# A change to a kernel

A Trainium2 kernel in raw Bass. Each change is traced through the code before it is run; then its result is given, and at the end why.

## The inputs

From the reference program:

~~~python
kernel_name = 'mk_cond_resid_d4_seqx_r4_a94a6c'
~~~

The reference program's inputs, by name, type and shape:

~~~text
x: float32 [4, 512, 256]
cond_8: float32 [4, 8]
L0_cond_skill_gate: float32 [8, 256, 1024]
L0_cond_skill_up: float32 [8, 256, 1024]
L0_cond_skill_down: float32 [8, 1024, 256]
L0_cond_shared_gate: float32 [256, 1024]
L0_cond_shared_up: float32 [256, 1024]
L0_cond_shared_down: float32 [1024, 256]
L1_cond_W_up: float32 [8, 512, 256]
L1_cond_b_up: float32 [8, 512]
L1_cond_W_gate: float32 [8, 512, 256]
L1_cond_b_gate: float32 [8, 512]
L1_cond_W_down: float32 [8, 256, 512]
L1_cond_b_down: float32 [8, 256]
L2_cond_weight: float32 [8, 256, 256]
L2_cond_mask: float32 [256, 256]
L2_cond_bias: float32 [256]
L3_cond_W_base: float32 [256, 256]
L3_cond_b_base: float32 [256]
L3_cond_As: float32 [8, 16, 256]
L3_cond_Bs: float32 [8, 256, 16]
~~~

## The kernel

This version passes the check below. Parts that the changes do not touch are left out, as marked.

~~~python
import numpy as np
import concourse.bass as bass
from concourse import mybir
from contextlib import ExitStack
F32 = mybir.dt.float32
F32R = mybir.dt.float32r
I32 = mybir.dt.int32
U32 = mybir.dt.uint32
ALU = mybir.AluOpType
ACT = mybir.ActivationFunctionType
AX = mybir.AxisListType
P = 128
B, S, D = 4, 512, 256
# ... lines 14 to 17 left out
KD = D // P
NQ = S // P
MLP_CHUNKS = I0 // P
C1 = H1 // P
RAW_SLOTS = 3
W_SLOTS = 4
KIND = 2 * 3
# ... lines 25 to 27 left out
HALF = S // 2
PAIRED = {0: 0, 2: 6}
JOINT = 2
SHARED = 2
OWN = (SHARED + 2 * MLP_CHUNKS, SHARED + 2 * MLP_CHUNKS, 2 * MLP_CHUNKS, 2 * MLP_CHUNKS)
# ... lines 33 to 37 left out
PRODUCTS, COPIES, SUMS, PARTS = 7, 3, 4, 3
# ... lines 39 to 61 left out
CA_HI_AT = {7: 0, 15: 1}
# ... lines 63 to 125 left out
def raw_slot(j):
    return (j - 1) % RAW_SLOTS
def raw_landed(j):
    return 64 * ((j - 1) // RAW_SLOTS + (raw_slot(j) > 0))
SLOTS = [[i % 4 if i < UNIT_AT[0] else i % 2 for i in range(OWN[0])],
# ... lines 131 to 135 left out
    earlier = [(b2, i2) for b2, i2 in IN_ORDER[:IN_ORDER.index((b, i))] if SLOTS[b2][i2] == SLOTS[b][i]]
    return earlier[-1] if earlier else None
X_LAST = 4 * JOINT + KD
def build(nc, t):
    ctx = ExitStack()
    with ctx:
        def sb(name, shape, dt=F32):
            return ctx.enter_context(nc.sbuf_tensor(name, shape, dt))
        def sem(name):
            return ctx.enter_context(nc.semaphore(name))
        raw = sb("raw", [P, RAW_SLOTS, KIND, 2 * P])
        w_hi = sb("w_hi", [P, W_SLOTS, KIND, P], F32R)
        w_lo = sb("w_lo", [P, W_SLOTS, KIND, P], F32R)
        res_hi = sb("res_hi", [P, 2, KIND, P], F32R)
        res_lo = sb("res_lo", [P, 2, KIND, P], F32R)
        early = sb("early", [P, B * NQ * D])
        x_nat = early[:, :].rearrange("p (b q d) -> p b q d", b=B, q=NQ)
        w2_raw = early[:, :].rearrange("p (g k d) -> p g (k d)", g=E, k=KD)
        x_hi = sb("x_hi", [P, KD, B * S], F32R)
        x_lo = sb("x_lo", [P, KD, B * S], F32R)
# ... lines 156 to 208 left out
        ident = sb("ident", [P, P])
# ... lines 210 to 237 left out
        bank_a = [ctx.enter_context(nc.psum_tensor(f"bank_a{n}", [P, S], F32)) for n in range(2)]
        bank_b = [ctx.enter_context(nc.psum_tensor(f"bank_b{n}", [P, S], F32)) for n in range(2)]
        out0 = ctx.enter_context(nc.psum_tensor("out0", [P, KD, S], F32))
        tail = ctx.enter_context(nc.psum_tensor("tail", [P, KD, S], F32))
# ... lines 242 to 244 left out
        first_down_in = [sem(f"first_down_in{c}") for c in range(2)]
        x0_in = [sem(f"x0_in{k}") for k in range(KD)]
# ... lines 247 to 276 left out
        a_ready = sem("a_ready")
        b_ready = sem("b_ready")
# ... lines 279 to 287 left out
        tail_free = sem("tail_free")
# ... lines 289 to 291 left out
        x_hi_ready = sem("x_hi_ready")
# ... lines 293 to 300 left out
        weights_lo = sem("weights_lo")
        bias1_staged = sem("bias1_staged")
        mine_staged = sem("mine_staged")
        out_ready = sem("out_ready")
        warm_ready = sem("warm_ready")
        x0_turned = sem("x0_turned")
        x0_copied = sem("x0_copied")
# ... lines 308 to 314 stand in the diff
        bank0_done = sem("bank0_done")
        end_down = sem("end_down")
        end_hi = sem("end_hi")
        end_f = sem("end_f")
        end_lo = sem("end_lo")
        end_rows = sem("end_rows")
        t_step = sem("t_step")
# ... lines 322 to 335 left out
        xs_last = early[:, 0:KD * S].rearrange("p (k s) -> p k s", k=KD)
        out_last = early[:, KD * S:KD * S + NQ * D].rearrange("p (q d) -> p q d", q=NQ)
        xs_last_hi = w_hi[:, 0:2, :, :].rearrange("p s n m -> p (s n m)")[:, 0:KD * S].rearrange("p (k s) -> p k s", k=KD)
        xs_last_lo = w_lo[:, 0:2, :, :].rearrange("p s n m -> p (s n m)")[:, 0:KD * S].rearrange("p (k s) -> p k s", k=KD)
        ca_last_hi = w_hi[:, 0:2, :, :].rearrange("p s n m -> p (s n m)")[:, KD * S:KD * S + KD * D]
        ca_last_lo = w_lo[:, 0:2, :, :].rearrange("p s n m -> p (s n m)")[:, KD * S:KD * S + KD * D]
        def w1_chunk(b, c):
            if b <= JOINT:
                return tuple(w[:, c].rearrange("p n m -> p (n m)") for w in (w1_hi, w1_lo))
            return tuple(x[:, c // 2, (c % 2) * KIND * P:(c % 2 + 1) * KIND * P] for x in (x_hi, x_lo))
        sums_of = lambda b: tail if b % 2 else out0
        spare_of = lambda b: out0 if b % 2 else tail
        bank_x, bank_y = ({b: banks[pair_tile(b)] for b in PAIRED} for banks in (bank_a, bank_b))
# ... lines 349 to 355 left out
        out_pair = out_sb[:, :, :].rearrange("p (k q) d -> p k (q d)", k=KD)
        t_tiles = {0: (out_pair[:, 0], sums_flat, xs[:, 0], out_pair[:, 1]),
                   2: (out_pair[:, 0], sums_flat, c3[:, :], out_pair[:, 1])}
        def main_blocks(m):
            return slice(16 * (m % 2), 16 * (m % 2) + 4)
        def sum_blocks(m):
            return slice(16 * (m % 2) + 4, 16 * (m % 2) + 8)
        def down_blocks(b, m):
            place = 8 + 2 * ((m + (0 if b else 1)) % 3)
            return slice(place, place + 2)
        def combined(b, x, n):
            start = (n // 2 + (0 if b else JOINT)) * S
            return x[:, n % 2, start:start + S]
        def wait(eng, semaphore, value):
            if not (isinstance(value, int) and value <= 0):
                eng.wait_ge(semaphore, value)
        def batch_cols(b):
            return bass.ds(b * S, S)
        def skill_index(b, n):
            return arg_l[b:b + 1, n:n + 1].bitcast(I32)
        def opcode_index(b):
            return arg_l[b:b + 1, 0:1].bitcast(I32)
        weight_slots = [(res_hi, res_lo, 0), (res_hi, res_lo, 1), (w_hi, w_lo, 2), (w_hi, w_lo, 3), (w_hi, w_lo, 0), (w_hi, w_lo, 1)]
        def split_slots(b, i):
            hi, lo, n = weight_slots[SLOTS[b][i]]
            return hi[:, n], lo[:, n]
        def own_raw(b, i):
            j = piece_of("own", b, i)
            return raw[:, raw_slot(j), :, (i % 2) * P:(i % 2 + 1) * P]
        def pair_raw(b, m):
            c = FIRST_JOINT[b] + m
            j = piece_of("joint", b, c)
            return raw[:, raw_slot(j), :, (c % 2) * P:(c % 2 + 1) * P], raw_in[raw_slot(j)], raw_landed(j)
        @block.sync
        def _(sp):
            def load_piece(j, gate, up, down):
                slot, (kind, b, c) = raw_slot(j), PIECE_ORDER[j]
                if j >= RAW_SLOTS:
                    kind2, b2, c2 = PIECE_ORDER[j - RAW_SLOTS]
                    if kind2 == "own":
                        sp.wait_ge(split_lo, splits_done(b2, c2 + 1) + (j == RAW_SLOTS))
                    else:
                        sp.wait_ge(pair_w_lo, PARTS * (PAIRED[b2] + c2 + 1 - FIRST_JOINT[b2]) + 2)
                m = c if kind == "joint" or (b < JOINT and c < SHARED) else (c - (SHARED if b < JOINT else 0)) % MLP_CHUNKS
                cols = slice(m * P, (m + 2) * P)
                if j == 1:
                    return load_by_chunk(slot, m, gate, up, down)
                for n, w in ((0, gate), (2, up)):
                    sp.dma_start(raw[:, slot, n:n + 2, :],
                                 w.rearrange("(k p) i -> p k i", p=P)[:, :, cols]).then_inc(raw_in[slot], 16)
                for half_n in range(2):
                    sp.dma_start(raw[:, slot, 4:6, half_n * P:(half_n + 1) * P],
                                 down[(m + half_n) * P:(m + half_n + 1) * P, :]
                                 .rearrange("p (j d) -> p j d", j=KD)).then_inc(raw_in[slot], 16)
            def load_by_chunk(slot, m, gate, up, down):
                for c in range(2):
                    place, rows = slice(c * P, (c + 1) * P), slice((m + c) * P, (m + c + 1) * P)
                    for n, w in ((0, gate), (2, up)):
                        sp.dma_start(raw[:, slot, n:n + 2, place],
                                     w.rearrange("(k p) i -> p k i", p=P)[:, :, rows]).then_inc(skill_in[c], 16)
                    sp.dma_start(raw[:, slot, 4:6, place], down[rows, :].rearrange("p (j d) -> p j d", j=KD)).then_inc(skill_in[c], 16)
            shared = [t["L0_cond_shared_" + n] for n in ("gate", "up", "down")]
            skill = [t["L0_cond_skill_" + n] for n in ("gate", "up", "down")]
            def skill_rows(b, n):
                e = sp.value_load(skill_index(b, n), min_val=0, max_val=E - 1)
                return [w[bass.ds(e, 1)].rearrange("a r c -> (a r) c") for w in skill]
            def load_l1(e, raw1, name):
                w = t["L1_cond_" + name][bass.ds(e, 1)].rearrange("a (n j) (k q i) -> q j (a k) n i", j=32, q=4, i=32)
                for q in range(4):
                    sp.dma_start(raw1[32 * q:32 * (q + 1)].rearrange("j k (n i) -> j k n i", i=32), w[q])\
                        .then_inc(w1_in, 16)
            l1_weights = ((raw_gate1, "W_gate"), (raw_down1, "W_down"), (raw_up1, "W_up"))
            x_rows = t["x"].rearrange("b (q p) d -> b p q d", q=NQ)
            def load_x(b):
                blocks = t["x"][b].rearrange("(n j) (k q i) -> q j k n i", j=32, q=4, i=32)
# ... lines 431 to 442 stand in the diff
            def first_l1(n):
                sp.wait_ge(*((l3_turn, 2), (l3_lo, 1))[n % 2])
                load_l1(sp.value_load(opcode_index(0), min_val=0, max_val=E - 1), *l1_weights[n])
            def later_l1(b):
                sp.wait_ge(turn_f, 3 * C1 * b)
                e = sp.value_load(opcode_index(b), min_val=0, max_val=E - 1)
                for turned_x, (raw1, name) in enumerate(l1_weights[1:] + l1_weights[:1], start=1):
                    if b == 1 and turned_x > 1:
                        sp.wait_ge(x_turn, turned_x)
                    load_l1(e, raw1, name)
            sp.wait_ge(route_step, 2)
            for j, (kind, b, c) in enumerate(PIECE_ORDER):
# ... lines 455 to 457 left out
                if kind == "own" and own_skill >= 0 and own_skill % MLP_CHUNKS == 0:
                    rows = skill_rows(b, own_skill // MLP_CHUNKS)
                load_piece(j, *(rows if kind == "own" and own_skill >= 0 else shared))
# ... lines 461 to 468 left out
                if (kind, b, c) == ("own", 1, 6):
                    sp.wait_ge(turn_f, 3 * C1)
# ... lines 471 to 474 left out
            def store_tiles(b, place, tiles, rows_ready):
                sp.wait_ge(out_ready, rows_ready)
                sp.dma_start(t["out"][b].rearrange("(q p) d -> p q d", q=NQ)[:, tiles], place[:, tiles]).then_inc(last_stored, 16)
            store_tiles(JOINT, out_sb, slice(0, 2), 2 * JOINT + 1)
# ... lines 479 to 481 left out
            sp.wait_ge(last_stored, 96)
        @block.gpsimd
        def _(pool):
            nc.gpsimd.memset(ident[:, :], 0.0).then_inc(const_pool, 1)
# ... lines 486 to 489 left out
            def share(ins):
                share_steps[0] += 1
                ins.then_inc(share_step, 1)
# ... lines 493 to 506 left out
            for q in range(4):
                rows = slice(32 * q, 32 * (q + 1))
# ... lines 509 to 526 left out
            pool.wait_ge(x0_turned, KD)
# ... lines 528 to 539 left out
            def store(b):
                pool.wait_ge(out_ready, 2 * (b + 1))
                pool.dma_start(t["out"][b].rearrange("(q p) d -> p q d", q=NQ), out_sb[:, :, :]).then_inc(rows_moved, 16)
# ... lines 543 to 567 left out
        def _(act):
            def split(b, i):
# ... lines 570 to 572 left out
                else:
                    act.wait_ge(raw_in[raw_slot(j)], raw_landed(j))
# ... lines 575 to 589 left out
                nc.scalar.activation(split_slots(b, i)[0], own_raw(b, i), ACT.Copy).then_inc(split_hi, 1)
            def units_before(b):
                return sum(n for b2, n in UNITS.items() if b2 < b)
            def activate(b, n, func, bias=None):
                g = hiddens_before(b) + n
                act.wait_ge(a_ready, g + 1)
# ... lines 596 to 599 left out
                nc.scalar.activation(hid[:, tile_of(g)], bank_a[tile_of(g)][:, :], func, **kw).then_inc(act_ready, 1)
            def hidden_hi(b, n):
# ... lines 602 to 606 left out
                nc.scalar.activation(hid_hi[:, tile_of(g)], hid[:, tile_of(g)], ACT.Copy).then_inc(hid_hi_ready, 1)
            def l3_operand_hi():
                act.wait_ge(l3_in, 48)
                nc.scalar.activation(a3_hi[:, :], a3, ACT.Copy).then_inc(l3_hi, 1)
                act.wait_ge(l3_f, 1)
                for b in range(B):
                    nc.scalar.activation(b3_y_hi[:, b * D:(b + 1) * D], b3_t[:, :], ACT.Copy, scale=y_lora[:, b:b + 1]).then_inc(l3_hi, 1)
            def later_x_hi(b):
# ... lines 615 to 617 left out
                nc.scalar.activation(x_hi[:, :, b * S:(b + 1) * S], x_turned[b].rearrange("p (k s) -> p k s", k=KD), ACT.Copy)\
                    .then_inc(x_hi_ready, 1)
            def turn_chunk_hi(b, c):
                act.wait_ge(turn_f, 3 * (C1 * b + c + 1))
                nc.scalar.activation(w1_chunk(b, c)[0], turned_w, ACT.Copy).then_inc(turn_hi, 1)
# ... lines 623 to 633 left out
            def combined_hi(b, which):
                steps = 4 * (b // JOINT)
                for n, step in which:
                    act.wait_ge(t_step, steps + step)
                    nc.scalar.activation(combined(b, x_hi, n), t_tiles[b][n], ACT.Copy).then_inc(t_hi, 1)
# ... lines 639 to 646 left out
            def pair_down_hi(b, m):
                blocks, _, _ = pair_raw(b, m)
                wait(act, pair_down, 2 * (PAIRED[b] + m - 2))
                nc.scalar.activation(w_hi_blocks[:, down_blocks(b, m)], blocks[:, 4:6], ACT.Copy).then_inc(pair_w_hi, 1)
            def pair_gates_hi(b, m):
# ... lines 652 to 660 left out
                nc.scalar.activation(w_hi_blocks[:, main_blocks(m)], blocks[:, 0:4], ACT.Copy).then_inc(pair_w_hi, 1)
            def pair_sums_hi(b, m):
                act.wait_ge(pair_w_sum, SUMS * (PAIRED[b] + m + 1))
                nc.scalar.activation(w_hi_blocks[:, sum_blocks(m)], sums[:, :, :], ACT.Copy).then_inc(pair_w_hi, 1)
            def pair_hidden_hi(b, m, n):
# ... lines 666 to 670 left out
                full, hi, _ = pair_tiles[b][n]
                nc.scalar.activation(hi, full, ACT.Copy).then_inc(pair_hid_hi, 1)
            def pair_unit(b, m):
# ... lines 674 to 682 left out
                nc.scalar.activation(first_copy[b], bank_x[b][:, :], ACT.Copy).then_inc(pair_copy, 1)
# ... lines 684 to 699 left out
                nc.scalar.activation(low_sum, bank_x[b][:, :], ACT.Copy).then_inc(pair_copy, 1)
# ... lines 701 to 704 left out
                nc.scalar.activation(high_sum, bank_y[b][:, :], ACT.Copy).then_inc(pair_copy, 1)
# ... lines 706 to 720 left out
            def weights_split_hi(hi, whole, ready):
                act.wait_ge(*ready)
                nc.scalar.activation(hi[:, :], whole, ACT.Copy).then_inc(weights_hi, 1)
            def residual_hi(b, stage):
                if b - 1 in PAIRED and stage == 0:
                    act.wait_ge(pair_down, 2 * units_before(b))
                for k in range(KD):
                    act.wait_ge(xs_ready, 4 * (b - 1) + 2 * stage + k + 1)
                    nc.scalar.activation(xs_hi[:, k], xs[:, k], ACT.Copy).then_inc(xs_hi_ready, 1)
            def closing():
# ... lines 731 to 733 left out
                for m in range(2 * C1):
                    activate(b, OWN[b] + m, ACT.Silu, (bias1, bias1_last)[m // C1][:, m % C1:m % C1 + 1])
                    hidden_hi(b, OWN[b] + m)
                    if m == 0:
                        for k in range(KD):
                            act.wait_ge(xs_ready, X_LAST + k + 1)
                            nc.scalar.activation(xs_last_hi[:, k], xs_last[:, k], ACT.Copy).then_inc(xs_hi_ready, 1)
                    if m == C1:
                        for k in range(KD):
                            act.wait_ge(xs_ready, X_LAST + KD + k + 1)
                            nc.scalar.activation(xs_hi[:, k], xs[:, k], ACT.Copy).then_inc(xs_hi_ready, 1)
                for n in range(2 * KD):
                    k, h = n // 2, n % 2
                    act.wait_ge(end_f, n + 1)
                    nc.scalar.activation(xs_last_hi[:, k, h * HALF:(h + 1) * HALF], xs_last[:, k, h * HALF:(h + 1) * HALF],
                                         ACT.Copy).then_inc(end_hi, 1)
                for q in (1, 3):
                    act.wait_ge(out_ready, 2 * JOINT + 4 + q)
                    act.dma_start(t["out"][b].rearrange("(q p) d -> p q d", q=NQ)[:, q:q + 1], out_last[:, q:q + 1])\
                       .then_inc(last_stored, 16)
            def first_head():
                for i in range(UNIT_AT[0]):
                    activate(0, i, ACT.Gelu_apprx_tanh)
                    if i == 0:
                        hidden_hi(0, i)
                    if i + SPLIT_AHEAD <= UNIT_AT[0]:
                        split(0, i + SPLIT_AHEAD)
                    if i:
                        hidden_hi(0, i)
                    if 0 <= i - X0_COPY_AT < KD:
                        k = i - X0_COPY_AT
                        nc.scalar.activation(out_pair[:, k], tail[:, k, :], ACT.Copy).then_inc(x0_copied, 1)
                    if i == X1_HI_AT:
                        later_x_hi(1)
                    if i == L3_HI_AT:
                        l3_operand_hi()
                    if i in T_HI_AT:
                        combined_hi(0, T_HI_AT[i])
                    if i == MAIN_AT:
                        pair_main_hi(0, 0)
                    if i == SUMS_AT[0] + 1:
# ... lines 775 to 777 left out
            def second():
                b = 1
                for i in range(OWN[b]):
# ... lines 781 to 799 left out
                    if i in CA_HI_AT:
                        done = CA_HI_AT[i]
                        weights_split_hi(ca_hi, out0[:, 1, :], (tail_ready, tails_before(done) + product_of(done, "ca")))
# ... lines 803 to 828 left out
            def pair_rest():
                b = JOINT + 1
                for i in range(OWN[b]):
# ... lines 832 to 840 left out
                        residual_hi(b, 0)
                    if i == C_PLACE[b] + 1:
                        weights_split_hi(c3_hi, c3[:, :], (weights_f, b + 1))
                    if i == A_REST_SPLIT:
                        weights_split_hi(a2_hi, a2[:, :], (a2_step, A_STEPS * (b + 1)))
                    if i in REST_LO_AT:
                        turn_chunk_hi(b, REST_LO_AT[i])
# ... lines 848 to 866 stand in the diff
            for m in range(UNITS[0]):
                pair_unit(0, m)
            second()
            pair_head()
            for m in range(UNITS[JOINT]):
                pair_unit(JOINT, m)
# ... lines 873 to 875 left out
        def _(dve):
            def split(b, i):
                dve.wait_ge(split_hi, highs_done(b, i))
                hi, lo = split_slots(b, i)
                nc.vector.tensor_tensor(lo, own_raw(b, i), hi.bitcast(F32), ALU.subtract).then_inc(split_lo, 1)
            def hidden(b, n, weight=None, bias=None):
                g = hiddens_before(b) + n
                dve.wait_ge(act_ready, g + 1)
                dve.wait_ge(b_ready, g + 1)
                tile, bank = hid[:, tile_of(g)], bank_b[tile_of(g)][:, :]
                if bias is not None:
                    ins = nc.vector.scalar_tensor_tensor(tile, bank, bias, tile, ALU.add, ALU.mult)
                elif weight is not None:
                    ins = nc.vector.scalar_tensor_tensor(tile, bank, weight, tile, ALU.mult, ALU.mult)
                else:
                    ins = nc.vector.tensor_tensor(tile, bank, tile, ALU.mult)
                ins.then_inc(hid_ready, 1)
            def hidden_lo(b, n):
                tile = tile_of(hiddens_before(b) + n)
                dve.wait_ge(hid_hi_ready, hiddens_before(b) + n + 1)
                nc.vector.tensor_tensor(hid_lo[:, tile], hid[:, tile], hid_hi[:, tile].bitcast(F32),
                                        ALU.subtract).then_inc(hid_lo_ready, 1)
# ... lines 898 to 906 left out
            def turn_chunk_lo(b, c):
                dve.wait_ge(turn_f, 3 * (C1 * b + c + 1))
                dve.wait_ge(turn_hi, C1 * b + c + 1)
                hi, lo = w1_chunk(b, c)
                nc.vector.tensor_tensor(lo, turned_w, hi.bitcast(F32), ALU.subtract).then_inc(turn_lo, 1)
# ... lines 912 to 937 left out
            def a2_step_n(b, n):
                wait(dve, a2_step, b * A_STEPS + n)
                if n == 0:
                    dve.wait_ge(w2_in, 48)
                    dve.wait_ge(picks_in, 16)
                    ins = nc.vector.tensor_scalar(a2[:, :], w2_raw[:, 0, :], picks[:, b, 2:3], None, ALU.mult)
                elif n < E:
                    ins = nc.vector.scalar_tensor_tensor(a2[:, :], w2_raw[:, n, :], picks[:, b, 2 + n:3 + n], a2[:, :],
                                                         ALU.mult, ALU.add)
                elif n == E:
                    ins = nc.vector.tensor_tensor(a2[:, :], a2[:, :], mask_nat[:, :], ALU.mult)
                else:
                    for k in range(KD):
                        block_k = a2[:, k * D + k * P:k * D + (k + 1) * P]
                        ins = nc.vector.tensor_tensor(block_k, block_k, ident[:, :], ALU.add)
                        if k == 0:
                            ins.then_inc(a2_step, 1)
                ins.then_inc(a2_step, 1)
# ... lines 956 to 959 left out
            def weights_split_lo(b, n, hi, lo, whole):
                dve.wait_ge(weights_hi, 3 * b + n)
                nc.vector.tensor_tensor(lo[:, :], whole, hi[:, :].bitcast(F32), ALU.subtract).then_inc(weights_lo, 1)
# ... lines 963 to 967 left out
            def x_sum(b):
                for k in range(KD):
                    cols = batch_cols(b)
                    nc.vector.tensor_tensor((xs if b <= JOINT else xs_last)[:, k], x_lo[:, k, cols].bitcast(F32),
                                            x_hi[:, k, cols].bitcast(F32), ALU.add).then_inc(xsum_ready, 1)
# ... lines 973 to 995 left out
            def closing():
                b = B - 1
                rows_done = tails_before(b) + product_of(b, "out")
                for m in range(2 * C1):
# ... lines 1000 to 1004 left out
                    if m == 0:
                        dve.wait_ge(xsum_ready, KD * B)
                        for k, done in enumerate(((bank0_done, 1), (down_done, hiddens_before(B)))):
                            dve.wait_ge(*done)
                            nc.vector.tensor_tensor(xs_last[:, k], tail[:, k, :], xs_last[:, k], ALU.add).then_inc(xs_ready, 1)
# ... lines 1010 to 1030 left out
                for h in range(2):
                    for k in range(KD):
                        dve.wait_ge(end_hi, 2 * k + h + 1)
                        nc.vector.tensor_tensor(half(xs_last_lo, k, h), half(xs_last, k, h), half(xs_last_hi, k, h).bitcast(F32),
                                                ALU.subtract).then_inc(end_lo, 1)
# ... lines 1036 to 1041 left out
            def closing_lo(n, lo, full, hi):
                for k in range(KD):
                    dve.wait_ge(xs_hi_ready, X_LAST + n + k + 1)
                    nc.vector.tensor_tensor(lo[:, k], full[:, k], hi[:, k].bitcast(F32), ALU.subtract).then_inc(xs_lo_ready, 1)
# ... lines 1046 to 1048 left out
            def chain(ins):
                steps[0] += 1
                ins.then_inc(prep_step, 1)
# ... lines 1052 to 1055 left out
            def later_x_lo(b):
                dve.wait_ge(x_turn, b)
                dve.wait_ge(x_hi_ready, KD + b)
                cols = slice(b * S, (b + 1) * S)
                nc.vector.tensor_tensor(x_lo[:, :, cols], x_turned[b].rearrange("p (k s) -> p k s", k=KD),
                                        x_hi[:, :, cols].bitcast(F32), ALU.subtract).then_inc(x_lo_ready, 1)
# ... lines 1062 to 1097 left out
            def l3_operand_lo():
# ... lines 1099 to 1101 left out
                for b in range(B):
                    cols = slice(b * D, (b + 1) * D)
# ... lines 1104 to 1229 left out
            def beside_l1(c):
# ... lines 1231 to 1237 left out
                elif c == 1:
                    dve.wait_ge(t_step, 7)
                    nc.vector.tensor_tensor(out_pair[:, 0], out_pair[:, 0], c3[:, :], ALU.subtract).then_inc(t_step, 1)
                    nc.vector.tensor_tensor(c3[:, :], sums_flat, c3[:, :], ALU.subtract).then_inc(t_step, 1)
# ... lines 1242 to 1259 left out
            def pair_sums(b, m):
                blocks, landed, count = pair_raw(b, m)
                done = SUMS * (PAIRED[b] + m)
# ... lines 1263 to 1268 left out
                dve.wait_ge(pair_w_sum, done + 1)
                nc.vector.tensor_tensor(sums[:, 1], sums[:, 0], blocks[:, 0], ALU.add).then_inc(pair_w_sum, 1)
                dve.wait_ge(pair_w_sum, done + 3)
                nc.vector.tensor_tensor(sums[:, 3], sums[:, 1], blocks[:, 1], ALU.add).then_inc(pair_w_sum, 1)
            def pair_main_lo(b, m, which=(0, 1)):
                blocks, _, _ = pair_raw(b, m)
                for n in which:
                    part, place = ((blocks[:, 0:4], main_blocks(m)), (blocks[:, 4:6], down_blocks(b, m)))[n]
# ... lines 1277 to 1279 left out
            def pair_sums_lo(b, m):
                dve.wait_ge(pair_w_hi, PARTS * (PAIRED[b] + m + 1))
                nc.vector.tensor_tensor(w_lo_blocks[:, sum_blocks(m)], sums[:, :, :], w_hi_blocks[:, sum_blocks(m)].bitcast(F32),
                                        ALU.subtract).then_inc(pair_w_lo, 1)
            def pair_hidden_lo(b, m, n):
                dve.wait_ge(pair_hid_hi, 2 * (PAIRED[b] + m) + n + 1)
                full, hi, lo = pair_tiles[b][n]
                nc.vector.tensor_tensor(lo, full, hi.bitcast(F32), ALU.subtract).then_inc(pair_hid_lo, 1)
# ... lines 1288 to 1407 left out
            nc.vector.memset(filler.bitcast(F32), 1.0).then_inc(warm_ready, 1)
            nc.vector.memset(ones[:, :], 1.0).then_inc(const_dve, 1)
            def first_down_parts(c):
                part = raw[:, raw_slot(0), 4:6, c * P:(c + 1) * P]
                dve.wait_ge(first_down_in[c], 16)
                nc.vector.tensor_copy(res_hi[:, c, 4:6], part).then_inc(first_down_hi, 1)
# ... lines 1414 to 1436 stand in the diff
                .then_inc(second_lo, 1)
            first_head()
            for m in range(UNITS[0]):
                pair_unit(0, m)
            second()
            pair_head()
# ... lines 1443 to 1447 left out
        def _(pe):
# ... lines 1449 to 1456 left out
            def gate_or_up(b, pair, half, weights, v_hi, v_lo):
                (hi, lo), n = weights, 2 * half
                bank = (bank_a, bank_b)[half][tile_of(hiddens_before(b) + pair)]
                for k in range(KD):
                    ins = product(bank[:, :], hi[:, n + k], lo[:, n + k], v_hi(k), v_lo(k), k == 0, k == KD - 1)
                ins.then_inc((a_ready, b_ready)[half], 1)
            def down(b, n, weights, banks, start, stop):
                hi, lo = weights
                tile = tile_of(hiddens_before(b) + n)
                pe.wait_ge(hid_hi_ready, hiddens_before(b) + n + 1)
                for j in range(KD):
                    nc.tensor.matmul(banks[:, j, :], hi[:, 4 + j], hid_hi[:, tile], start=start, stop=False)
                    nc.tensor.matmul(banks[:, j, :], lo[:, 4 + j], hid_hi[:, tile], start=False, stop=False)
                pe.wait_ge(hid_lo_ready, hiddens_before(b) + n + 1)
                for j in range(KD):
                    ins = nc.tensor.matmul(banks[:, j, :], hi[:, 4 + j], hid_lo[:, tile], start=False, stop=stop)
                ins.then_inc(down_done, 1)
            def wait_pair_free(b, pair):
# ... lines 1475 to 1495 stand in the diff
                if (b, i) == (0, 2):
                    pe.wait_ge(split_lo, splits_done(0, 1))
                elif b or i >= 2:
                    pe.wait_ge(split_lo, splits_done(b, i))
                else:
                    pe.wait_ge(second_lo, 1)
                gate_up(b, hidden_of(b, i), split_slots(b, i),
                        lambda k: x_hi[:, k, batch_cols(b)], lambda k: x_lo[:, k, batch_cols(b)])
            def l0_down(b, i):
# ... lines 1505 to 1510 left out
                down(b, hidden_of(b, i), split_slots(b, i), sums_of(b), i == 0 and b in PAIRED, False)
            def last_down(b):
                down(b, -1, split_slots(b - 1, OWN[b - 1] - 1), tail, False, True)
            def last_down_banks():
                hi, lo = split_slots(B - 1, OWN[B - 1] - 1)
                tile = tile_of(hiddens_before(B) - 1)
                pe.wait_ge(hid_lo_ready, hiddens_before(B))
                for j, done in ((0, bank0_done), (1, down_done)):
                    product(tail[:, j, :], hi[:, 4 + j], lo[:, 4 + j], hid_hi[:, tile], hid_lo[:, tile], False, True)\
                        .then_inc(done, 1)
# ... lines 1521 to 1529 left out
            def c_product(b):
                if b == 0:
                    pe.wait_ge(tail_free, 1)
# ... lines 1533 to 1537 left out
                for k in range(KD):
                    rows, cols = slice(k * P, (k + 1) * P), bass.ds(b * D, D)
                    ins = product(spare_of(b)[:, 0, k * D:(k + 1) * D], a3_hi[:, rows], a3_lo[:, rows],
                                  b3_y_hi[:, cols], b3_y_lo[:, cols], True, True)
                ins.then_inc(tail_ready, 1)
            def ca_product(b):
# ... lines 1544 to 1551 left out
                for j in range(KD):
                    for k in range(KD):
                        rows = slice(k * D + j * P, k * D + (j + 1) * P)
                        cols = slice(k * D, (k + 1) * D)
                        ins = product(place[:, 1, j * D:(j + 1) * D], a2_hi[:, rows], a2_lo[:, rows],
                                      c3_hi[:, cols], c3_lo[:, cols], k == 0, k == KD - 1)
                ins.then_inc(tail_ready, 1)
            def x4_tiles(tiles, bank_of):
                for q in tiles:
                    rows = slice(q * P, (q + 1) * P)
                    for k in range(KD):
                        cols = slice(k * D, (k + 1) * D)
                        ins = product(bank_of(q), xs_hi[:, k, rows], xs_lo[:, k, rows], ca_hi[:, cols], ca_lo[:, cols],
                                      k == 0, k == KD - 1)
                return ins
            def x4(b):
                pe.wait_ge(xs_lo_ready, 4 * (b - 1) + 4)
                pe.wait_ge(weights_lo, 3 * b)
                x4_tiles(range(NQ), lambda q: spare_of(b)[:, q // 2, (q % 2) * D:(q % 2 + 1) * D]).then_inc(tail_ready, 1)
            def closing():
# ... lines 1572 to 1594 left out
                (hi, lo), tile = chunk_weights(m), tile_of(hiddens_before(B) + m)
                pe.wait_ge(hid_hi_ready, hiddens_before(B) + m + 1)
                for j in range(KD):
                    nc.tensor.matmul(tail[:, j, :], hi[:, 4 + j], hid_hi[:, tile], start=False, stop=False)
                    nc.tensor.matmul(tail[:, j, :], lo[:, 4 + j], hid_hi[:, tile], start=False, stop=False)
                    pe.wait_ge(hid_lo_ready, hiddens_before(B) + m + 1)
                    nc.tensor.matmul(tail[:, j, :], hi[:, 4 + j], hid_lo[:, tile], start=False, stop=True).then_inc(end_down, 1)
                pe.wait_ge(out_ready, 2 * JOINT + 1)
                x4_tiles((3,), lambda q: out0[:, 0, 0:D]).then_inc(tail_ready, 1)
                banks = (bank_a[0], bank_b[0], bank_a[1], bank_b[1])
                rows = lambda q: slice(q * P, (q + 1) * P)
                def high_rows(k, h):
                    cols = slice(k * D, (k + 1) * D)
                    pe.wait_ge(end_hi, 2 * k + h + 1)
                    for q in (2 * h, 2 * h + 1):
                        nc.tensor.matmul(banks[q][:, 0:D], xs_last_hi[:, k, rows(q)], ca_last_hi[:, cols], start=k == 0, stop=False)
                        nc.tensor.matmul(banks[q][:, 0:D], xs_last_hi[:, k, rows(q)], ca_last_lo[:, cols], start=False, stop=False)
                def low_rows(h):
                    pe.wait_ge(end_lo, KD * (h + 1))
                    for q in (2 * h, 2 * h + 1):
                        for k in range(KD):
                            ins = nc.tensor.matmul(banks[q][:, 0:D], xs_last_lo[:, k, rows(q)], ca_last_hi[:, k * D:(k + 1) * D],
                                                   start=False, stop=k == KD - 1)
                        ins.then_inc(end_rows, 1)
                high_rows(0, 0)
                high_rows(0, 1)
                high_rows(1, 0)
# ... lines 1622 to 1631 stand in the diff
                    l0_gate_up(0, i)
                    if i == C_PLACE[0]:
                        c_product(0)
                    if i:
                        l0_down(0, i - 1)
            def second():
# ... lines 1638 to 1660 left out
            def pair_product_of(b0, m, k):
                start = 16 * (m % 2)
                cols = lambda x, b, j: x[:, j, b * S:(b + 1) * S]
                bank_x_, bank_y_ = bank_x[b0], bank_y[b0]
                bank, block, n = ((bank_x_, 0, (b0, 0)), (bank_y_, 1, (b0, 1)), (bank_x_, 5, 1), (bank_y_, 6, 2),
# ... lines 1666 to 1671 left out
                nc.tensor.matmul(bank[:, :], w2, v_hi, start=False, stop=True, skip_group_check=not begin).then_inc(pair_product, 1)
            def pair_down_of(b, m, n):
# ... lines 1674 to 1676 left out
                _, hi, lo = pair_tiles[b][1 - n]
                blocks = down_blocks(b, m)
                for j in range(KD):
                    ins = product((out0, tail)[n][:, j, :], w_hi_blocks[:, blocks.start + j], w_lo_blocks[:, blocks.start + j],
                                  hi, lo, m == 0 and n == 1, m + 1 == UNITS[b] and n == 0)
                ins.then_inc(pair_down, 1)
            def first_unit_end(b, n, weights, v_hi, v_lo):
# ... lines 1684 to 1689 left out
                nc.tensor.matmul(bank[:, :], lo[:, 3], v_hi(1), start=False, stop=True).then_inc(b_ready, 1)
# ... lines 1691 to 1825 left out
~~~

## The check

Each version is built for the chip and then run in the instruction-level simulator with its race detector on. The run must end, and the outputs must be finite and agree with the reference within bounds. A version can fail by a data race, a semaphore race, a deadlock, NaN or inf, wrong values, a read of memory that it has not written, or a refusal by the build. The simulator fills memory that was never written with NaN and refuses most reads of bytes that still belong to an earlier tile. The race detector takes semaphore waits and drains, with what follows from them, as order. Queue order serves between TensorE's matmuls and transposes, except in the row-tile case below; on another engine it does not order a compute instruction's write after an earlier compute instruction's read, whatever the distance. It also counts as data races, when nothing orders them, two engines on one PSUM bank and 32-partition quadrant, reads included; two matmuls from different row tiles of one tiling mode into one bank and quadrant; and two Pool instructions in which different Q7 cores both read or both write the same 16 partitions, the cores being counted from each operand's start partition. A wait on an engine's compute instruction covers its earlier compute instructions. Most reads of SBUF or PSUM bytes last written under another tensor's name are refused, padding included.

## Change 1, to the kernel above

~~~diff
--- before.py
+++ after.py
@@ -308,7 +308,7 @@
         first_hi = sem("first_hi")
         first_lo = sem("first_lo")
         first_x_lo = sem("first_x_lo")
-        first_in = [sem(f"first_in{k}") for k in range(KD)]
+        first_in = sem("first_in")
         second_hi = sem("second_hi")
         second_lo = sem("second_lo")
         first_down_hi = sem("first_down_hi")
@@ -431,12 +431,11 @@
                 for q in range(4):
                     sp.dma_start(x_landed[b][32 * q:32 * (q + 1)].rearrange("j (k n i) -> j k n i", k=KD, i=32),
                                  blocks[q]).then_inc(x_in[b], 16)
-            for k in range(KD):
-                cols = slice(k * P, (k + 1) * P)
-                sp.dma_start(x_nat[:, 0, :, cols], x_rows[0][:, :, cols]).then_inc(x0_in[k], 16)
-                for n, w in ((0, shared[0]), (2, shared[1])):
-                    if (k, n) != (0, 0):
-                        sp.dma_start(raw[:, raw_slot(0), n + k, 0:P], w[k * P:(k + 1) * P, 0:P]).then_inc(first_in[k], 16)
+            for h in range(2):
+                sp.dma_start(x_nat[:, 0, 2 * h:2 * h + 2, :], x_rows[0][:, 2 * h:2 * h + 2, :]).then_inc(x0_in[h], 16)
+                if h == 0:
+                    sp.dma_start(raw[:, raw_slot(0), 2:4, 0:P],
+                                 shared[1].rearrange("(k p) i -> p k i", p=P)[:, :, 0:P]).then_inc(first_in, 16)
             for n, w in ((0, shared[0]), (2, shared[1])):
                 sp.dma_start(raw[:, raw_slot(0), n:n + 2, P:2 * P],
                              w.rearrange("(k p) i -> p k i", p=P)[:, :, P:2 * P]).then_inc(second_in, 16)
@@ -848,19 +847,21 @@
                     if i == CA_LAST + 1:
                         weights_split_hi(ca_last_hi, spare_of(b)[:, 1, :], (tail_ready, tails_before(b) + product_of(b, "ca")))
             act.dma_start(logits[:, :], t["cond_8"]).then_inc(cond_in, 16)
-            act.dma_start(raw[:, raw_slot(0), 0, 0:P], t["L0_cond_shared_gate"][0:P, 0:P]).then_inc(first_in[0], 16)
+            act.dma_start(raw[:, raw_slot(0), 0:2, 0:P],
+                          t["L0_cond_shared_gate"].rearrange("(k p) i -> p k i", p=P)[:, :, 0:P]).then_inc(first_in, 16)
             act.wait_ge(const_dve, 1)
             nc.scalar.activation(spare[0:B, 1:2], ones[:, 0:1], ACT.Exp)
             act.wait_ge(route_step, 3)
             nc.scalar.activation(expo[:, :], logits[:, :], ACT.Exp, bias=neg_max[:, :],
                                  accum_out=zsum[:, :]).then_inc(exp_done, 1)
             nc.scalar.activation(spare[0:B, 2:3], ones[:, 0:1], ACT.Gelu_apprx_tanh)
-            for k in range(KD):
-                act.wait_ge(x0_turned, k + 1)
-                nc.scalar.activation(x_hi[:, k, 0:S], tail[:, k, :], ACT.Copy).then_inc(x_hi_ready, 1)
-                rows = slice(k * P, (k + 1) * P)
+            for h in range(2):
+                act.wait_ge(x0_turned, h + 1)
+                cols = slice(h * HALF, (h + 1) * HALF)
+                nc.scalar.activation(x_hi[:, :, cols], tail[:, :, cols], ACT.Copy).then_inc(x_hi_ready, 1)
+                rows = slice(h * P, (h + 1) * P)
                 act.dma_start(raw[:, raw_slot(0), 4:6, rows], t["L0_cond_shared_down"][rows, :].rearrange("p (j d) -> p j d", j=KD))\
-                   .then_inc(first_down_in[k], 16)
+                   .then_inc(first_down_in[h], 16)
             act.wait_ge(second_in, 32)
             nc.scalar.activation(res_hi[:, 1, 0:4], raw[:, raw_slot(0), 0:4, P:2 * P], ACT.Copy).then_inc(second_hi, 1)
             first_head()
@@ -1414,23 +1415,24 @@
                 dve.wait_ge(first_down_hi, c + 1)
                 nc.vector.tensor_tensor(res_lo[:, c, 4:6], part, res_hi[:, c, 4:6].bitcast(F32), ALU.subtract)\
                     .then_inc(split_lo, 1)
-            def first_parts(k):
-                part = raw[:, raw_slot(0), k:4:2, 0:P]
-                dve.wait_ge(first_in[k], 32)
-                nc.vector.tensor_copy(res_hi[:, 0, k:4:2], part).then_inc(first_hi, 1)
-                dve.wait_ge(first_hi, k + 1)
-                nc.vector.tensor_tensor(res_lo[:, 0, k:4:2], part, res_hi[:, 0, k:4:2].bitcast(F32), ALU.subtract)\
+            def first_parts_hi():
+                dve.wait_ge(first_in, 32)
+                nc.vector.tensor_copy(res_hi[:, 0, 0:4], raw[:, raw_slot(0), 0:4, 0:P]).then_inc(first_hi, 1)
+            def first_parts_lo():
+                dve.wait_ge(first_hi, 1)
+                nc.vector.tensor_tensor(res_lo[:, 0, 0:4], raw[:, raw_slot(0), 0:4, 0:P], res_hi[:, 0, 0:4].bitcast(F32), ALU.subtract)\
                     .then_inc(first_lo, 1)
-            def first_x_parts(k):
-                dve.wait_ge(x_hi_ready, k + 1)
-                nc.vector.tensor_tensor(x_lo[:, k, 0:S], tail[:, k, :], x_hi[:, k, 0:S].bitcast(F32), ALU.subtract)\
-                    .then_inc(tail_free if k else first_x_lo, 1)
+            def first_x_parts(h):
+                dve.wait_ge(x_hi_ready, h + 1)
+                cols = slice(h * HALF, (h + 1) * HALF)
+                nc.vector.tensor_tensor(x_lo[:, :, cols], tail[:, :, cols], x_hi[:, :, cols].bitcast(F32), ALU.subtract)\
+                    .then_inc(tail_free if h else first_x_lo, 1)
             route_maximum()
             route_top2()
             route_norm()
-            first_parts(0)
+            first_parts_hi()
             first_x_parts(0)
-            first_parts(1)
+            first_parts_lo()
             first_x_parts(1)
             dve.wait_ge(second_hi, 1)
             nc.vector.tensor_tensor(res_lo[:, 1, 0:4], raw[:, raw_slot(0), 0:4, P:2 * P], res_hi[:, 1, 0:4].bitcast(F32), ALU.subtract)\
@@ -1475,21 +1477,30 @@
                 if pair >= 2 or b:
                     pe.wait_ge(hid_ready, same_tile_before(hiddens_before(b) + pair) + 1)
             def first_gate_up():
-                (hi, lo), cols = split_slots(0, 0), slice(0, S)
-                banks = ((bank_a[0][:, :], 0), (bank_b[0][:, :], 2))
-                for k in range(KD):
-                    pe.wait_ge(first_hi, k + 1)
-                    pe.wait_ge(x_hi_ready, k + 1)
+                hi, lo = split_slots(0, 0)
+                banks = ((bank_a[0], 0), (bank_b[0], 2))
+                pe.wait_ge(first_hi, 1)
+                for h in range(2):
+                    cols = slice(h * HALF, (h + 1) * HALF)
+                    pe.wait_ge(x_hi_ready, h + 1)
                     for bank, n in banks:
-                        nc.tensor.matmul(bank, hi[:, n + k], x_hi[:, k, cols], start=k == 0, stop=False)
-                    pe.wait_ge(first_lo, k + 1)
+                        for k in range(KD):
+                            nc.tensor.matmul(bank[:, cols], hi[:, n + k], x_hi[:, k, cols], start=k == 0, stop=False)
+                    if h == 0:
+                        first_low_x(0, banks, hi, cols)
+                    pe.wait_ge(first_lo, 1)
                     for bank, n in banks:
-                        nc.tensor.matmul(bank, lo[:, n + k], x_hi[:, k, cols], start=False, stop=False)
-                    pe.wait_ge(tail_free if k else first_x_lo, 1)
-                    for (bank, n), done in zip(banks, (a_ready, b_ready)):
-                        ins = nc.tensor.matmul(bank, hi[:, n + k], x_lo[:, k, cols], start=False, stop=k == KD - 1)
-                        if k == KD - 1:
-                            ins.then_inc(done, 1)
+                        for k in range(KD):
+                            nc.tensor.matmul(bank[:, cols], lo[:, n + k], x_hi[:, k, cols], start=False, stop=h == 0 and k == KD - 1)
+                    if h == 1:
+                        first_low_x(1, banks, hi, cols)
+            def first_low_x(h, banks, hi, cols):
+                pe.wait_ge(tail_free if h else first_x_lo, 1)
+                for (bank, n), done in zip(banks, (a_ready, b_ready)):
+                    for k in range(KD):
+                        ins = nc.tensor.matmul(bank[:, cols], hi[:, n + k], x_lo[:, k, cols], start=False, stop=h == 1 and k == KD - 1)
+                    if h == 1:
+                        ins.then_inc(done, 1)
             def l0_gate_up(b, i):
                 if b == 0 and i == 0:
                     return first_gate_up()
@@ -1622,10 +1633,11 @@
                 low_rows(0)
                 high_rows(1, 1)
                 low_rows(1)
-            def turn_first_x(k):
-                pe.wait_ge(x0_in[k], 16)
-                for q in range(NQ):
-                    ins = nc.tensor.transpose(tail[:, k, q * P:(q + 1) * P], x_nat[:, 0, q, k * P:(k + 1) * P], ident[:, :])
+            def turn_first_x(h):
+                pe.wait_ge(x0_in[h], 16)
+                for k in range(KD):
+                    for q in (2 * h, 2 * h + 1):
+                        ins = nc.tensor.transpose(tail[:, k, q * P:(q + 1) * P], x_nat[:, 0, q, k * P:(k + 1) * P], ident[:, :])
                 ins.then_inc(x0_turned, 1)
             def first_head():
                 for i in range(UNIT_AT[0]):
~~~

### Trace

1. The hunks in order.
- Semaphores: `first_in` becomes one semaphore.
- Sync queue: batch 0 of x loads by halves of q onto `x0_in[h]`; one DMA brings up into `raw[:, 2, 2:4, 0:128]` (`raw_slot(0)` = (-1) % 3 = 2).
- Scalar queue: one DMA brings gate into `raw[:, 2, 0:2, 0:128]`; the copy `tail` to `x_hi` goes by column half over both k.
- Vector: `first_parts` splits into `first_parts_hi` and `first_parts_lo`; `first_x_parts(h)` reads `tail[:, :, cols]`.
- Tensor, `first_gate_up`: half-width groups in `bank_a[0]` and `bank_b[0]`, new `first_low_x`.
- Tensor, `turn_first_x(h)`: transposes into both k of `tail`, q in (2h, 2h+1).

2. Sizes. KD = 2, NQ = 4, HALF = 256. `tail` is [128, 2, 512] fp32; each `tail[:, k, :]` is 2048 bytes per partition, one bank. Call them T0 and T1. Every access to them here spans all four quadrants.

3. Does `first_in` still count correctly? Two DMAs increment it by 16 each, one per queue. The printed wait is `dve.wait_ge(first_in, 32)`, the full total, so both are needed. They write blocks 0:2 and 2:4 of columns 0:128, which is exactly what `first_parts_hi` reads. `first_parts_lo` reads `res_hi[:, 0, 0:4]` behind `dve.wait_ge(first_hi, 1)`, which closes the same-engine read after write. `first_hi` and `first_lo` now end at 1, and the printed waits ask for 1.

4. Do the x loads match the transposes? h = 0 lands q 0 and 1 with all 256 columns and `turn_first_x(0)` reads q in (0, 1), k in (0, 1) behind `x0_in[0]` at 16. h = 1 does the same for q 2 and 3. Each semaphore gets one DMA. Only the last of four transposes increments `x0_turned`; the Trainium skill, "TensorE: Matmul & The Clock Gate", states that matmuls finish in program order, so that increment covers the four.

5. Which banks does each turn write? `tail[:, k, q * P:(q + 1) * P]`:
- h = 0: T0 columns 0:128 and 128:256, T1 the same; `x0_turned` = 1.
- h = 1: T0 columns 256:384 and 384:512, T1 the same; `x0_turned` = 2.
Before the change turn k wrote bank Tk alone, and the readers of turn k read Tk alone. Now both turns write both banks.

6. Who reads `tail` after turn 0? On Scalar, h = 0: `act.wait_ge(x0_turned, 1)`, then `activation(x_hi[:, :, cols], tail[:, :, cols], ACT.Copy)` reads columns 0:256 of T0 and T1 and takes `x_hi_ready` to 1. On Vector, `first_x_parts(0)` waits `x_hi_ready` at 1, reads the same columns of both banks and increments `first_x_lo`.

7. Is turn 1 ordered against those reads? Its only wait is `pe.wait_ge(x0_in[1], 16)`. The calls of `turn_first_x` are left out. They must both precede the h = 1 part of `first_gate_up`, whose wait on `x_hi_ready` at 2 needs `x0_turned` at 2, and that function is one unbroken body, so both turns come before it. The printed Tensor waits on `x_hi_ready` and `first_x_lo` all lie inside it, after turn 1. The Scalar copy of h = 0 waits only for turn 0. So turn 1 writes T0 and T1 with no printed order against the Scalar read of them. The Vector read of h = 0 follows `x_hi_ready` at 1, which follows only `x0_turned` at 1, so it is unordered against turn 1 too. The columns differ, but the Trainium skill, "PSUM — Partial Sum Buffer", says two engines on one bank and quadrant collide even at disjoint columns, and the check counts it as a data race.

8. Scalar against Vector, which needs no unseen line. Scalar's h = 1 copy waits `x0_turned` at 2 and reads columns 256:512 of T0 and T1. Vector's `first_x_parts(0)` reads columns 0:256 of the same banks. Is either behind the other? Between the two Scalar copies stand a `dma_start` and `act.wait_ge(x0_turned, h + 1)`, with no wait on `first_x_lo`. Vector's read waits `x_hi_ready` at 1, not 2. By step 7 the increment of `x0_turned` to 2 precedes the Tensor wait on `first_x_lo`, so no chain runs through Tensor. Two engines read the same banks and quadrants unordered, which the check counts, reads included. In the passing code Vector read T0 while Scalar read T1. `first_x_parts(1)` is ordered: it waits `x_hi_ready` at 2.

9. Do the half-width groups sum correctly? For `bank_a[0]`, h = 0, columns 0:256: hi·x_hi for k = 0 (start) and 1, then hi·x_lo for both k in `first_low_x(0)`, then lo·x_hi for both k with stop on the last: six terms. h = 1 starts on columns 256:512; by the same PSUM page, a start clears the written-bits of the whole bank but keeps the data. The h = 0 group has issued all six matmuls before that start and gets none after, so its sum survives. h = 1 takes hi·x_hi, lo·x_hi, hi·x_lo, again six. `a_ready` and `b_ready` each get one increment, on the last matmul into their bank, as before.

10. Operand waits on Tensor. `hi` follows `first_hi` at 1 and `lo` follows `first_lo` at 1. `x_hi` halves follow `x_hi_ready` at 1 and 2; `x_lo` half 0 follows `first_x_lo`, half 1 `tail_free`. Vector's order is hi, x(0), lo, x(1), and none of these waits on a gate or up matmul, so no cycle forms. The changed code's totals of `x_hi_ready` (2), `x0_turned` (2), `tail_free` and `first_down_in` are unchanged, so `KD + b` in `later_x_lo` and `pool.wait_ge(x0_turned, KD)` hold. `c_product(0)` waits `tail_free` at 1, which still marks Vector's last printed read of `tail` here.

11. Legality. The copies read one PSUM operand of shape [128, 2, 256] with a later step of one 2 KiB bank, which stays in the partition's part of `tail` and reaches the next bank; Scalar and Vector may read PSUM so. Matmul outputs of 256 columns lie within one bank. No SBUF or PSUM allocation changes.

12. Weighing. Counts, written bytes and sums close in steps 3, 4, 9 and 10, and step 11 finds no ground for refusal. The bank conflicts on `tail` stand: first turn 1's transposes against the Scalar copy of half 0, then Scalar's half 1 read against Vector's half 0 read. The second is unordered on every schedule from printed lines alone. The forecast is a data race in PSUM at the very start of the kernel.

Verdict before the run: it fails with a data race (chance of passing: 4 in 100).

### Result

The version failed with a data race.

~~~text
PsumBankConflict: PSUM bank conflict (core 0): PE WRITE(tail) and the earlier Activation READ(tail) both use PSUM bank 6, partitions 0-31, and nothing orders them: the earlier instruction is Activation instruction #6 and engine PE is only synchronized with Activation instructions through #0.
Prior Instruction I-1078 : ACT Activation wait:S[x0_turned]>=1 out=[dt.float32r@x_hi_set:[[4096, 128], [2048, 2], [1, 256]]] in=[dt.float32@tail_set:[[1024, 128], [512, 2], [1, 256]], 0, 1, 0] func=ActivationFunctionType.Copy  update:S[x_hi_ready]++1
Current Instruction I-3817 :  PE Matmult wait:S[x0_in1]>=16 out=[dt.float32@tail_set+256:[[1024, 128], [1, 128]]] in=[dt.float32@ident_set:[[128, 128], [1, 128]], dt.float32@early_set+512:[[4096, 128], [1, 128]]] start_tensor_calc=True stop_tensor_calc=True is_transpose=True tile_size=(128, 128) tile_position=(0, 0) 
~~~

## Trying a fix

Step 7 found it: `turn_first_x(1)`, waiting only for `x0_in[1]`, writes `tail` from column 256, bank 6, unordered against Scalar's half 0 copy. One Tensor wait for `first_x_lo` at 1 covers that copy, Vector's read, and step 8's pair through `x0_turned` at 2.

~~~diff
--- before.py
+++ after.py
@@ -1636,4 +1636,6 @@
             def turn_first_x(h):
                 pe.wait_ge(x0_in[h], 16)
+                if h:
+                    pe.wait_ge(first_x_lo, 1)
                 for k in range(KD):
                     for q in (2 * h, 2 * h + 1):
~~~

`first_x_lo` at 1 follows Vector's half 0 read, which follows Scalar's. Turn 1 then starts after both, and Scalar's half 1 copy follows turn 1. No count changes. Vector's printed path to `first_x_lo` needs turn 0 only, so a deadlock is likely only if a left-out routing step waits on Tensor work after turn 1. Left-out users of the changed semaphores, and the half-width groups not yet reached by the run, remain smaller risks. Chance of passing: 85 in 100.

The patched version passed the check.

The run confirms that one Tensor wait, `pe.wait_ge(first_x_lo, 1)` before turn 1, clears the check; the patched version was not run on a chip. It cures the fault, since turn 1 now follows both half 0 reads. It gives up the overlap of turn 1 with those reads; the loads and products by halves stay. A bank of `tail` for each half is another place to mend. The half-width groups passed, but no run tested them alone.

## Why change 1 failed

The deciding rule comes from the Trainium skill, "PSUM — Partial Sum Buffer": two engines on one bank and quadrant collide even at disjoint columns. In the original kernel turn k and its readers used only `tail[:, k, :]`, a bank each.

A chip would be harmed where the accesses overlap in time: that page reports a collision error and wrong data for the reader (not run).

The trace in hindsight. Step 7 decided it, on the bank map of step 5. Step 7 placed turn 1 by inference, the calls of `turn_first_x` being left out; the run agrees with that placement. Step 8 leaned on the same placement, though it and step 12 claimed to need no unseen line; a left-out Tensor wait between the two turns could have ordered that pair, as the patch's wait does. Its fault, Scalar's half 1 read against `first_x_parts(0)`, was not reported in the failing run; in the patched version the wait orders that pair too, through `x0_turned` at 2. The patch alters neither the half-width groups of step 9 nor the waits of step 3, and they passed in the simulator.

To carry over. When a change re-cuts a pipelined PSUM tensor from one piece per bank to column halves, list the banks that each piece's writer and readers touch: two engines on disjoint columns of one bank and quadrant still need a semaphore between them, or a bank each.
